# A change to a kernel

A Trainium2 kernel in raw Bass. Each change is traced through the code before it is run; then its result is given, and at the end why.

## The inputs

The reference program's inputs, by name, type and shape:

~~~text
x: float32 [4, 256, 256]
ctx_1024: float32 [4, 256, 128]
fside_BxSx2_0: float32 [4, 256, 2]
g_xattn: float32 [2]
g_ffn: float32 [2]
L0_xattn_in_proj_w: float32 [256, 128]
L0_xattn_conv_w: float32 [256, 1, 4]
L0_xattn_conv_b: float32 [256]
L0_xattn_x_proj_w: float32 [40, 256]
L0_xattn_dt_proj_w: float32 [256, 8]
L0_xattn_dt_proj_b: float32 [256]
L0_xattn_A_log: float32 [256, 16]
L0_xattn_D: float32 [256]
L0_ffn_gate_w: float32 [8, 256]
L0_ffn_gate_proj: float32 [8, 176, 256]
L0_ffn_up_proj: float32 [8, 176, 256]
L0_ffn_down_proj: float32 [8, 256, 176]
L1_xattn_Wq: float32 [256, 256]
L1_xattn_Wkv: float32 [128, 512]
L1_xattn_Wout: float32 [256, 256]
L1_xattn_bout: float32 [256]
L1_ffn_W_gate: float32 [16, 256]
L1_ffn_W_qkv: float32 [768, 256]
~~~

## The kernel

This version passes the check below. Parts that the changes do not touch are left out, as marked.

~~~python
from contextlib import ExitStack
import concourse.bass as bass
from concourse import mybir
F32 = mybir.dt.float32
BF16 = mybir.dt.bfloat16
I32 = mybir.dt.int32
ALU = mybir.AluOpType
ACT = mybir.ActivationFunctionType
AX = mybir.AxisListType
P = 128
B, L, C = 4, 256, 256
T = B * L // P
NT = B * L
# ... lines 14 to 18 left out
H1, D1 = 32, 8
H2, D2 = 16, 16
# ... lines 21 to 27 left out
RING = 4
BCR = 3
UNITS = 2 * B
# ... lines 31 to 34 left out
LAG = 2
# ... lines 36 to 39 left out
def flamingo_program(nc, d, out):
    ctx = ExitStack()
    with ctx:
        def sb(name, shape, dt=F32):
            return ctx.enter_context(nc.sbuf_tensor(name, shape, dt))
        sems = {}
        def S(name):
            if name not in sems:
                sems[name] = ctx.enter_context(nc.semaphore(name))
            return sems[name]
        x = sb("x", [P, T, C])
        xn = sb("xn", [P, T, C])
        xnT = sb("xnT", [P, 2, NT])
# ... lines 53 to 67 left out
        ident = sb("ident", [P, P])
# ... lines 69 to 86 left out
        va2 = sb("va2", [P, T, 32])
# ... lines 88 to 94 left out
        def at(o, shape, dt=F32, rows=P, row0=0):
# ... lines 96 to 110 left out
        WEIGHTS = DBU + 2048
# ... lines 112 to 139 left out
        parts = sb("parts", [P, 3, 2, NT], BF16)
# ... lines 141 to 149 left out
        PAIR = 2 * 16 * 256 // 2
        slot_at = [BCAT, PAIR, WEIGHTS, 0]
        assert BCAT + PAIR <= WEIGHTS
        Pb = [at(WEIGHTS + PAIR + 1024 * n, [4 * 256]) for n in range(4)]
# ... lines 154 to 169 left out
        mx = sb("mx", [P, 2, 2, 16])
# ... lines 171 to 174 left out
        mrow = sb("mrow", [48, 2, 256], BF16)
        rec = sb("rec", [P, T, 16])
        kt = [xn[:, 4 * h:4 * h + 4, :].rearrange("p t c -> p (t c)")[:, 0:4 * 147]
              .rearrange("p (t r) -> p t r", t=4) for h in range(2)]
        kb = sb("kb", [P, T, D2], BF16)
        qr, osb, attn = k1T, k2T, xn
# ... lines 181 to 190 left out
        psum = ctx.enter_context(nc.psum_tensor("psum", [P, 8, 512], F32))
        def bank(i, n=1):
            return psum[:, i:i + n, :].rearrange("p a b -> p (a b)")
# ... lines 194 to 198 left out
        def batch_of(u):
# ... lines 200 to 209 stand in the diff
            return 6 + (NF * q + NF - 1) % 2
# ... lines 211 to 219 left out
        def _(sp):
# ... lines 221 to 305 left out
            def load_k(u):
                k, b = 16 * half_of(u), batch_of(u)
                sp.dma_start(ks[u % RING][0:ROWS1, :, :],
                             kd.rearrange("h c a e t -> (c a e) h t")[:, k:k + 16, L * b:L * b + L])\
                  .then_inc(S(f"k_slot{u % RING}"), 16)
            def load_q(u):
                k, b = 16 * half_of(u), batch_of(u)
                for c in range(3):
                    sp.dma_start(qs[u % RING][24 * c:24 * c + 24, :, :],
                                 qd.rearrange("h a e t -> (a e) h t")[:, k:k + 16, L * b:L * b + L])\
                      .then_inc(S(f"q_slot{u % RING}"), 16)
# ... lines 317 to 319 left out
            def store_q(half, k):
                for c in range(3):
                    sp.wait_ge(S(f"q_parts{k}"), 3 * half + c + 1)
                    sp.dma_start(qd[16 * k:16 * k + 16, c, :, 512 * half:512 * half + 512],
# ... lines 324 to 330 stand in the diff
            sp.wait_ge(S("prod_ready"), SCANS)
# ... lines 332 to 351 left out
            load_q(3)
# ... lines 353 to 360 stand in the diff
                        store_q(1, 0)
                    load_q(u + LAG)
                    if u == LAG:
# ... lines 364 to 366 left out
            def store_q2(half):
                for k in range(2):
                    for c, name in enumerate(("q2_high", "q2_mid", "q2_low")):
                        sp.wait_ge(S(name), 2 * half + k + 1)
                        sp.dma_start(q2d[8 * k:8 * k + 8, c, :, 512 * half:512 * half + 512],
                                     parts[:, c, k, 512 * half:512 * half + 512]).then_inc(S("q2_stored"), 16)
                sp.wait_ge(S("q2_stored"), 96 * (half + 1))
            def load_q2(b):
                rows_of = q2d.rearrange("h a e t -> (a e) h t")[:, :, L * b:L * b + L]
                for r, n in ((0, 48), (48, 48), (96, 32)):
# ... lines 377 to 397 stand in the diff
            sp.wait_ge(S("stored"), 16 * (T // 2))
        @block.tensor
        def _(pe):
# ... lines 401 to 496 left out
            def turn_half(half, k, at, ready="xn2", turned="n2_turned"):
                for t in range(4 * half, 4 * half + 4):
                    if k == 0 and ready:
                        pe.wait_ge(S(ready), t + 1)
                    m = pe.transpose(psum[:, at, P * (t % 4):P * (t % 4) + P], xn[:, t, P * k:P * k + P], ident[:, :])
                m.then_inc(S(turned), 1)
# ... lines 503 to 525 left out
            def down(q, t):
                if t == 0:
                    pe.wait_ge(S("gu_done"), NF * (q + 1))
                for f in range(NF):
# ... lines 530 to 538 left out
                    m = pe.matmul(psum[:, down_bank(q), C * t:C * t + C],
                                  hid[:, f, L * (q % 2) + P * t:L * (q % 2) + P * t + P], downT[:, f, :],
# ... lines 541 to 567 stand in the diff
                                  xnT[:, kk, 512 * half:512 * half + 512], start=(kk == 0), stop=(kk == 1))
# ... lines 569 to 579 stand in the diff
# ... lines 580 to 618 left out
# ... lines 619 to 676 stand in the diff
                    for k in range(2):
                        pe.matmul(dst, xnT[:, k, P * t:P * t + P], wout[:, k, :], start=(k == 0), stop=False)
                    m = pe.matmul(dst, onesr[:, :], bout[:, :], start=False, stop=True)
                m.then_inc(S("proj1"), 1)
            def gate_logits(half, at):
                for t in range(4 * half, 4 * half + 4):
                    for k in range(2):
                        m = pe.matmul(psum[:, at, H2 * (t % 4):H2 * (t % 4) + H2], xnT[:, k, P * t:P * t + P],
                                      wg16[:, k, :], start=(k == 0), stop=(k == 1))
                m.then_inc(S("gate_logit"), 1)
            def q2_half(half, k, at):
                for kk in range(2):
                    m = pe.matmul(bank(at), wqkv[:, kk, P * k:P * k + P], xnT[:, kk, 512 * half:512 * half + 512],
                                  start=(kk == 0), stop=(kk == 1))
                m.then_inc(S("q2_proj"), 1)
            def keys_values(t, at):
                for kk in range(2):
                    m = pe.matmul(bank(at), xnT[:, kk, P * t:P * t + P], wqkv[:, kk, C:3 * C],
                                  start=(kk == 0), stop=(kk == 1))
                m.then_inc(S("kv_proj"), 1)
            def turn_keys(half, at):
                pe.wait_ge(S("kt_ready"), half + 1)
                for t in range(4):
# ... lines 700 to 736 stand in the diff
                        pe.wait_ge(S("m_copied1"), 2)
                    if job == 1:
                        pe.wait_ge(S("n2_out"), 3)
                    if job == 2:
                        pe.wait_ge(S("n2_out"), 4)
                    if job > 2:
                        pe.wait_ge(S("q_out"), 4 + job - 2)
# ... lines 744 to 747 left out
            def probs1(u, g, kt, at):
                for j in range(4):
                    m = pe.matmul(psum[:, at + j // 2, 256 * (j % 2):256 * (j % 2) + 256],
                                  ks[u % RING][0:ROWS1 + 3, 4 * g + j, P * kt:P * kt + P],
                                  qs[u % RING][0:ROWS1 + 3, 4 * g + j, :], start=True, stop=True)
                return m
# ... lines 754 to 801 stand in the diff
                for j in range(2):
                    h = 4 * g + 2 * jj + j
# ... lines 804 to 808 left out
            def probs2(b, g, kt, at):
                q0 = P * kt
                n = 256 - q0
                for jj in range(2):
# ... lines 813 to 816 left out
                    pe.matmul(o, kx2[:, L * b + q0:L * b + q0 + P], qx2[b][:, h:h + 2, q0:256],
                              start=False, stop=False, skip_group_check=True)
# ... lines 819 to 825 stand in the diff
            def done(ins, c):
                ins.then_inc(S(f"q_parts{k}"), 1)
                eng.wait_ge(S(f"q_parts{k}"), count + c + 1)
            if n == 0:
                eng.wait_ge(S("k_stored"), 288)
                eng.wait_ge(S("q_out"), 4 * half + 2 * k + 2)
# ... lines 832 to 849 left out
        def _(act):
# ... lines 851 to 855 left out
            def rstd_half(half, n=2):
                hs = slice(4 * half, 4 * half + 4)
                act.wait_ge(S(f"mv{n}"), half + 1)
                link(act.activation(lnv[:, hs], mv[:, hs, 1], ACT.Ln, bias=consts[:, 0:1]))
                act.activation(rstd[:, hs], lnv[:, hs], ACT.Exp, scale=-0.5).then_inc(S(f"rstd{n}"), 1)
            def turned_out(half, k, at):
                act.wait_ge(S("n2_turned"), 2 * half + k + 1)
                act.activation(xnT[:, k, 512 * half:512 * half + 512], bank(at), ACT.Copy).then_inc(S("n2_out"), 1)
            def q_out(half, n, k, at):
                act.wait_ge(S("q_proj"), 4 * half + 2 * k + n + 1)
                if half == n == k == 0:
# ... lines 867 to 877 stand in the diff
# ... lines 878 to 1099 left out
            for f in range(NF):
# ... lines 1101 to 1104 left out
                    second_weight(3)
# ... lines 1106 to 1147 stand in the diff
                act.activation(gt[:, hs, :], gt[:, hs, :], ACT.Exp).then_inc(S("gexp"), 1)
            def keys_out(half, at):
                act.wait_ge(S("ks_turned"), half + 1)
# ... lines 1151 to 1178 stand in the diff
            def link(ins):
# ... lines 1180 to 1260 left out
            for i in range(1, SCANS):
# ... lines 1262 to 1266 left out
                if q >= 0:
                    for f in weighed.get(p, ()):
# ... lines 1269 to 1279 stand in the diff
                    pool.tensor_copy(o[:, :, 0:16], mb[:, :, :])
                    link(pool.tensor_tensor(mr[:, :, :], mr[:, :, :], mb[:, :, :], ALU.subtract))
# ... lines 1282 to 1302 stand in the diff
                pool.tensor_copy(parts[:, 1, k, hs], qr[:, k, hs]).then_inc(S("q2_mid"), 1)
                pool.wait_ge(S("q2_mid"), 2 * half + k + 1)
                pool.tensor_tensor(parts[:, 2, k, hs], qr[:, k, hs], parts[:, 1, k, hs], ALU.subtract)\
# ... lines 1306 to 1315 stand in the diff
            def link(ins):
# ... lines 1317 to 1394 left out
                v.scalar_tensor_tensor(xs, bank(down_bank(q)), tg[:, 2:3], xs, ALU.mult, ALU.add).then_inc(S("x2"), 1)
            def residual(n, turned, banks, gate, name, t0=0):
                for c in range(n):
                    v.wait_ge(S(turned), t0 // 2 + c + 1)
                    xs = x[:, t0 + 2 * c:t0 + 2 * c + 2, :].rearrange("p a b -> p (a b)")
                    v.scalar_tensor_tensor(xs, bank(banks[c]), tg[:, gate:gate + 1], xs, ALU.mult, ALU.add)\
                     .then_inc(S(name), 1)
# ... lines 1402 to 1412 left out
            def half_stats(half, n=2, t0=0):
                for t in range(max(4 * half, t0), 4 * half + 4):
                    last = tile_stats(t, n)
                link(last)
                for t in range(4 * half, 4 * half + 4):
                    last = v.bn_aggr(mv[:, t, :], stats[:, t, :])
                last.then_inc(S(f"mv{n}"), 1)
            def half_apply(half, n=2):
                v.wait_ge(S(f"rstd{n}"), half + 1)
# ... lines 1422 to 1437 stand in the diff
                hs = slice(2 * q, 2 * q + 2)
# ... lines 1439 to 1516 left out
            for f in range(NF):
# ... lines 1518 to 1522 left out
                if f == 2:
                    for t in (4, 5):
# ... lines 1525 to 1556 stand in the diff
                v.tensor_copy(gl[:, hs, :], psum[:, at, 0:4 * H2].rearrange("p (t e) -> p t e", t=4))\
                 .then_inc(S("gl_read"), 1)
                v.wait_ge(S("gl_read"), half + 1)
# ... lines 1560 to 1562 left out
            def best_weight(half):
                hs = slice(4 * half, 4 * half + 4)
# ... lines 1565 to 1577 stand in the diff
                g4 = kvp[:, t % 2, :].rearrange("p (s h e) -> p s h e", s=2, h=H2)
                v.wait_ge(S("kv_proj"), t + 1)
                v.tensor_tensor(g4, bank(at).rearrange("p (s h e) -> p s h e", s=2, h=H2),
                                gi[:, t, :].unsqueeze(1).unsqueeze(3).to_broadcast([P, 2, H2, D2]), ALU.mult)\
                 .then_inc(S("kv_read"), 1)
                v.wait_ge(S("kv_read"), t + 1)
# ... lines 1584 to 1587 left out
            def key_stack(half):
# ... lines 1589 to 1591 left out
                for c in range(3):
# ... lines 1593 to 1597 left out
                    for a in range(3):
                        r = D2 * (3 * c + a)
                        v.tensor_copy(kt[half][:, :, r:r + D2], src)
# ... lines 1601 to 1665 stand in the diff
    import concourse.bacc as bacc
# ... lines 1667 to 1738 left out
~~~

## The check

Each version is built for the chip and then run in the instruction-level simulator with its race detector on. The run must end, and the outputs must be finite and agree with the reference within bounds. A version can fail by a data race, a semaphore race, a deadlock, NaN or inf, wrong values, a read of memory that it has not written, or a refusal by the build. The simulator fills memory that was never written with NaN and refuses most reads of bytes that still belong to an earlier tile.

## Change 1, to the kernel above

~~~diff
--- before.py
+++ after.py
@@ -200,10 +200,29 @@
             return 2 * (u // 4) + u % 2
         def half_of(u):
             return u // 2 % 2
-        def m_loaded(tag, u):
-            return 48 * (u // RING + 1 if tag == "1" else UNITS // RING + 1)
+        def m_loaded(u):
+            return 48 * (u // RING + 1)
         ctx_jobs_of = {2: (0,), 3: (1,), 4: (2, 3), 5: (4, 5), 6: (6, 7), 7: (8, 9)}
         unit_after = {1: 2, 2: 3, 4: 4, 5: 5, 7: 6, 8: 7}
+        maxima_at = {(v, i): range(16 * v + 2 * i, 16 * v + 2 * i + 2) for v in range(LAG, UNITS) for i in range(8)}
+        for v, s, i0, counts in ((8, 9, 1, (2, 3, 3, 3, 3, 2)), (9, 10, 0, (2,) * 8), (10, 12, 2, (4,) * 4),
+                                 (11, 13, 0, (6, 4, 4, 2))):
+            for c in range(len(counts)):
+                n = 16 * v + sum(counts[:c])
+                maxima_at[s, i0 + c] = range(n, n + counts[c])
+        prob_of = {s: s - LAG for s in range(LAG, UNITS + LAG)}
+        prob_of.update({11: 8, 12: 9, 13: 10, 14: 11})
+        turn_at = {(v + 1, 1): v for v in range(1, UNITS)}
+        turn_at.update({(10, 1): 8, (11, 1): 9, (12, 7): 10, (13, 6): 11})
+        STEPS = range(LAG, 16)
+        def value_at(s, i):
+            if i == 0:
+                return 4 * prob_of[s - 1] + 3 if s - 1 in prob_of else None
+            return 4 * prob_of[s] + i // 2 - 1 if i % 2 == 0 and s in prob_of else None
+        def half_at(s):
+            return 0 if s < 8 else 1
+        def side_place(s, i):
+            return (0, 8 * (s - 8) + i) if s < 11 else (1, 8 * (s - 11) + i - 1)
         def y_bank(q):
             return 4 + q % 2
         def down_bank(q):
@@ -324,7 +343,7 @@
                                  parts[:, c, k, 512 * half:512 * half + 512]).then_inc(S("q_stored"), 16)
                 sp.wait_ge(S("q_stored"), 48 * (2 * half + k + 1))
             def load_m(u):
-                sp.wait_ge(S("m_copied1"), u + 1)
+                sp.wait_ge(S("m_copied"), u + 1)
                 for c in range(3):
                     sp.dma_start(qs[u % RING][ROWS1 + c:ROWS1 + 1 + c, :, :], mrow[16 * c:16 * c + 16, u % 2, :])\
                       .then_inc(S(f"m_slot{u % RING}"), 16)
@@ -353,8 +372,8 @@
             load_m(1)
             for u in range(LAG, UNITS):
                 if u + LAG < UNITS:
-                    sp.wait_ge(S("lt1"), 8 * (u - LAG + 1))
-                    sp.wait_ge(S("logit1"), 16 * (u - LAG + 1))
+                    sp.wait_ge(S("lt"), 8 * (u - LAG + 1))
+                    sp.wait_ge(S("logit"), 16 * (u - LAG + 1))
                     load_k(u + LAG)
                     if u == LAG:
                         load_m(u)
@@ -377,21 +396,17 @@
                     sp.dma_start(qs2[b][r:r + n, :, :], rows_of[0:n]).then_inc(S(f"q_slot{b}"), 16)
                 sp.dma_start(qx2[b][0:16, :, :], rows_of[32:48]).then_inc(S(f"q_slot{b}"), 16)
             def load_m2(b):
-                sp.wait_ge(S("m_copied2"), b + 1)
+                sp.wait_ge(S("m_copied"), UNITS + b + 1)
                 for c in range(3):
                     sp.dma_start(qx2[b][16 + c:17 + c, :, :], mrow[16 * c:16 * c + 16, b % 2, :])\
                       .then_inc(S(f"m_slot{b}"), 16)
-            store_q2(0)
-            for b in range(2):
-                sp.wait_ge(S("lt1"), 8 * (b + RING + 1))
-                load_q2(b)
-            load_m2(0)
-            store_q2(1)
-            for b in range(2, B):
-                sp.wait_ge(S("lt1"), 8 * (b + RING + 1))
-                load_q2(b)
-            for b in range(1, B):
-                load_m2(b)
+            for half in range(2):
+                store_q2(half)
+                for b in (2 * half, 2 * half + 1):
+                    sp.wait_ge(S("lt"), 8 * (b + RING + 1))
+                    load_q2(b)
+                for b in (2 * half, 2 * half + 1):
+                    load_m2(b)
             for t in range(T // 2):
                 sp.wait_ge(S("fin_ready"), t + 1)
                 sp.dma_start(ot[:, 2 * t:2 * t + 2, :], x[:, 2 * t:2 * t + 2, :]).then_inc(S("stored"), 16)
@@ -541,27 +556,29 @@
                                   start=(f == 0), stop=(f == NF - 1))
                 if t:
                     m.then_inc(S("down"), 1)
-            def some_maxima(tag, maxima, s, i, jj, at=0):
-                n = 16 * s + 2 * i + jj
+            def maxima(n):
+                u, i, jj = n // 16, n % 16 // 2, n % 2
+                if n % 16 == 0:
+                    (ready1(u) if u < UNITS else ready2(u - UNITS))
                 if n >= 2:
-                    pe.wait_ge(S("max" + tag), n - 1)
-                maxima(s, i, jj, at).then_inc(S("logit" + tag), 1)
+                    pe.wait_ge(S("max"), n - 1)
+                (maxima1(u, i, jj) if u < UNITS else maxima2(u - UNITS, i, jj)).then_inc(S("logit"), 1)
             def ready1(u):
                 pe.wait_ge(S(f"k_slot{u % RING}"), 16 + 16 * (u // RING + 1))
                 pe.wait_ge(S(f"q_slot{u % RING}"), 48 * (u // RING + 1))
-            def maxima1(u, i, jj, at):
+            def maxima1(u, i, jj):
                 qt, g = i // 4, i % 4
                 for j in range(2):
                     h = 4 * g + 2 * jj + j
-                    m = pe.matmul(psum[:, at + jj, 256 * j:256 * j + 256],
+                    m = pe.matmul(psum[:, jj, 256 * j:256 * j + 256],
                                   qs[u % RING][0:ROWS1, h, P * qt:P * qt + P],
                                   ks[u % RING][0:ROWS1, h, :], start=True, stop=True)
                 return m
-            def turn_m(u, at, tag="1"):
-                pe.wait_ge(S("m_parts" + tag), u + 1)
+            def turn_m(u, at):
+                pe.wait_ge(S("m_parts"), u + 1)
                 for qt in range(2):
                     m = pe.transpose(psum[0:48, at, P * qt:P * qt + P], m3[:, u % 2, qt, :], ident[:, :])
-                m.then_inc(S("m_turned" + tag), 1)
+                m.then_inc(S("m_turned"), 1)
             def q_half(half, n, k, at):
                 for kk in range(2):
                     m = pe.matmul(bank(at), (wq1, wq2)[n][:, kk, P * k:P * k + P],
@@ -569,11 +586,8 @@
                 m.then_inc(S("q_proj"), 1)
             def early_maxima(n):
                 if n == 0:
-                    ready1(0)
                     pe.wait_ge(S("q_out"), 4)
-                if n == 16:
-                    ready1(1)
-                some_maxima("1", maxima1, n // 16, n % 16 // 2, n % 2)
+                maxima(n)
             pe.wait_ge(S("ld_moe"), 64)
             pe.wait_ge(S("ld_down"), 16)
             for q in range(3):
@@ -619,58 +633,43 @@
             for t in range(2):
                 down(3, t)
             pe.wait_ge(S("ld_heads"), 32)
-            def attention(tag, units, first, slots_ready, maxima, probs, values, side):
-                for s in range(first, units + LAG + 1):
-                    for i in range(8):
-                        if s < units:
-                            if i == 0:
-                                slots_ready(s)
-                            some_maxima(tag, maxima, s, i, 0)
-                        if i == 1 and 1 <= s <= units:
-                            if s > LAG + 1:
-                                pe.wait_ge(S("o_norm" + tag), 2 * (s - LAG - 1))
-                            if tag == "1" and s == LAG + 1:
-                                pe.wait_ge(S("q_out"), 8)
-                            if tag == "1" and s == LAG:
-                                pe.wait_ge(S("x2"), 4)
-                            turn_m(s - 1, 7, tag)
-                        u = s - LAG
-                        if 0 <= u < units:
-                            n = 8 * u + i
-                            if i == 0:
-                                pe.wait_ge(S(f"m_slot{u % RING}"), m_loaded(tag, u))
-                            if n >= 2:
-                                pe.wait_ge(S("prob" + tag), n - 1)
-                            probs(u, i // 2, i % 2, 2 + 2 * (i % 2)).then_inc(S("lt" + tag), 1)
-                        if s < units:
-                            some_maxima(tag, maxima, s, i, 1)
-                        if i % 2 == 0:
-                            G = 4 * u + i // 2 - 1
-                            if 0 <= G < 4 * units:
-                                pe.wait_ge(S("prob" + tag), 2 * G + 2)
-                                if G:
-                                    pe.wait_ge(S("o_copied" + tag), G)
-                                for kt in range(2):
-                                    q0 = P * kt if tag == "2" else 0
-                                    for j in range(4):
-                                        m = pe.matmul(psum[32 * j:32 * j + 32, 6, q0:256], values(G, kt, j),
-                                                      Pb[2 * (G % 2) + kt][:, (256 - q0) * j:(256 - q0) * (j + 1)],
-                                                      start=(kt == 0), stop=(kt == 1), skip_group_check=True,
-                                                      tile_position=(0, 32 * j))
-                                m.then_inc(S("o_sum" + tag), 1)
-                        if i in (2, 4) and 0 <= u - 1 < units:
-                            qt = i // 2 - 1
-                            pe.wait_ge(S("o_copied" + tag), 4 * u)
-                            pe.wait_ge(S("m_copied" + tag), min(s, units))
-                            if qt or u >= 2:
-                                pe.wait_ge(S("o_norm" + tag), 2 * (u - 1) + qt)
-                            for g in range(4):
-                                m = pe.transpose(psum[:, 7, P * g:P * g + P],
-                                                 osb[:, (u - 1) % 2, 256 * g + P * qt:256 * g + P * qt + P],
-                                                 ident[:, :])
-                            m.then_inc(S("o_turned" + tag), 1)
-                        if side:
-                            side(s, i)
+            def weighed_values(G):
+                u = G // 4
+                pe.wait_ge(S("prob"), 2 * G + 2)
+                if G:
+                    pe.wait_ge(S("o_copied"), G)
+                for kt in range(2):
+                    q0 = P * kt if u >= UNITS else 0
+                    for j in range(4):
+                        v = values1(G, kt, j) if u < UNITS else va2[:, 2 * (u - UNITS) + kt, :]
+                        m = pe.matmul(psum[32 * j:32 * j + 32, 6, q0:256], v,
+                                      Pb[2 * (G % 2) + kt][:, (256 - q0) * j:(256 - q0) * (j + 1)],
+                                      start=(kt == 0), stop=(kt == 1), skip_group_check=True,
+                                      tile_position=(0, 32 * j))
+                m.then_inc(S("o_sum"), 1)
+            def turn_values(s, u, qt):
+                pe.wait_ge(S("o_copied"), 4 * u + 4)
+                pe.wait_ge(S("m_copied"), {9: 8, 10: 9, 12: 10, 13: 11, 14: 12, 15: 12}.get(s, s))
+                if u or qt:
+                    pe.wait_ge(S("o_norm"), 2 * u + qt)
+                for g in range(4):
+                    m = pe.transpose(psum[:, 7, P * g:P * g + P], osb[:, u % 2, 256 * g + P * qt:256 * g + P * qt + P],
+                                     ident[:, :])
+                m.then_inc(S("o_turned"), 1)
+            def turn_maxima(s, u):
+                if s == LAG:
+                    pe.wait_ge(S("x2"), 4)
+                elif s == LAG + 1:
+                    pe.wait_ge(S("q_out"), 8)
+                else:
+                    pe.wait_ge(S("o_norm"), {10: 14, 11: 16, 12: 18, 13: 20}.get(s, 2 * (s - LAG - 1)))
+                if s == 7:
+                    pe.wait_ge(S("a_out0"), 2)
+                if s == 8:
+                    pe.wait_ge(S("x3"), 2)
+                if s == 11:
+                    pe.wait_ge(S("a_out1"), 2)
+                turn_m(u, 7)
             def project(half, c, at):
                 for t in range(4 * half + 2 * c, 4 * half + 2 * c + 2):
                     dst = psum[:, at, C * (t % 2):C * (t % 2) + C]
@@ -700,37 +699,53 @@
                     pe.transpose(psum[:, at, P * t:P * t + P], kt[half][:, t, 0:P], ident[:, :])
                     m = pe.transpose(psum[0:19, at + 1, P * t:P * t + P], kt[half][:, t, P:P + 19], ident[:, :])
                 m.then_inc(S("ks_turned"), 1)
-            def side1(s, i):
-                j = 8 * (s - UNITS) + i
-                if j in (-3, -2):
-                    if j == -3:
-                        pe.wait_ge(S("o_norm1"), 2 * (UNITS - 3))
-                    else:
-                        pe.wait_ge(S("a_out0"), 1)
-                    turn_half(0, j + 3, 7, None, "a_turned")
-                if j == 0:
-                    pe.wait_ge(S("max1"), 16 * UNITS)
+            def side(s, i):
+                half, p = side_place(s, i)
+                if (s, i) in ((6, 6), (10, 6)):
+                    pe.wait_ge(S("o_norm"), 8 * (half_at(s) + 1))
+                    turn_half(half_at(s), 0, 7, None, "a_turned")
+                if (s, i) in ((6, 7), (10, 7)):
+                    pe.wait_ge(S(f"a_out{half_at(s)}"), 1)
+                    turn_half(half_at(s), 1, 7, None, "a_turned")
+                if (s, i) == (7, 6):
+                    pe.wait_ge(S("o_norm"), 10)
                     pe.wait_ge(S("a_out0"), 2)
+                    project(0, 0, 7)
+                if (s, i) == (7, 7):
+                    pe.wait_ge(S("x3"), 1)
+                    project(0, 1, 7)
+                if (s, i) == (11, 0):
+                    pe.wait_ge(S("max"), 16 * 10)
+                    pe.wait_ge(S("a_out1"), 2)
                     for c in range(2):
-                        project(0, c, c)
-                if j == 6:
-                    pe.wait_ge(S("x3"), 2)
+                        project(1, c, c)
+                if p == 2:
+                    pe.wait_ge(S("max"), 16 * (UNITS + 2 * half))
+                    pe.wait_ge(S("x3"), 2 * half + 2)
                     for k in range(2):
-                        turn_half(0, k, k, "xn3", "n3_turned")
-                if j == 7:
-                    pe.wait_ge(S("n3_out0"), 2)
-                    gate_logits(0, 1)
-                    q2_half(0, 0, 0)
-                if j == 8:
-                    pe.wait_ge(S("gl_read"), 1)
-                    q2_half(0, 1, 1)
-                if 9 <= j < 13:
-                    t = j - 9
-                    if t < 2:
-                        pe.wait_ge(S("q2_read"), t + 1)
-                    else:
-                        pe.wait_ge(S("kv_read"), t - 1)
-                    keys_values(t, t % 2)
+                        turn_half(half, k, k, "xn3", "n3_turned")
+                if p == 3:
+                    pe.wait_ge(S(f"n3_out{half}"), 2)
+                    gate_logits(half, 1)
+                    q2_half(half, 0, 0)
+                if p == 4:
+                    pe.wait_ge(S("gl_read"), half + 1)
+                    q2_half(half, 1, 1)
+                if p == 5:
+                    for n in range(2):
+                        pe.wait_ge(S("q2_read"), 2 * half + n + 1)
+                        keys_values(4 * half + n, n)
+                if p == 6:
+                    for n in range(2):
+                        pe.wait_ge(S("kv_read"), 4 * half + n + 1)
+                        keys_values(4 * half + n + 2, n)
+                if p == 8:
+                    pe.wait_ge(S("kv_read"), 4 * half + 4)
+                    turn_keys(half, 0)
+                job = 8 * (s - LAG) + i - 3
+                if 0 <= job < 6:
+                    if job == 0:
+                        pe.wait_ge(S("m_copied"), 2)
                 job = 8 * (s - LAG) + i - 3
                 if 0 <= job < 6:
                     if job == 0:
@@ -754,48 +769,10 @@
             def values1(G, kt, j):
                 h = (2 * batch_of(G // 4) + kt) * H1 + 16 * half_of(G // 4) + 4 * (G % 4) + j
                 return vflat[:, V1 * h:V1 * h + 32]
-            attention("1", UNITS, LAG, ready1, maxima1, probs1,
-                      values1,
-                      side1)
-            pe.wait_ge(S("kv_read"), 4)
-            turn_keys(0, 0)
-            pe.wait_ge(S("o_norm1"), 2 * UNITS)
-            pe.wait_ge(S("prob1"), 8 * UNITS)
-            for k in range(2):
-                turn_half(1, k, 2 + k, None, "a_turned")
-            def side2(s, i):
-                j = 8 * s + i
-                if j == 1:
-                    pe.wait_ge(S("a_out1"), 2)
-                    for c in range(2):
-                        project(1, c, 2 + c)
-                if j == 6:
-                    for k in range(2):
-                        turn_half(1, k, 4 + k, "xn3", "n3_turned")
-                if j == 7:
-                    pe.wait_ge(S("n3_out1"), 2)
-                    pe.wait_ge(S("x3"), 4)
-                    gate_logits(1, 2)
-                    q2_half(1, 0, 3)
-                if j == 8:
-                    q2_half(1, 1, 4)
-                if 9 <= j < 13:
-                    t = j - 5
-                    if t == 5:
-                        pe.wait_ge(S("gl_read"), 2)
-                    if t > 5:
-                        pe.wait_ge(S("kv_read"), t - 1)
-                    keys_values(t, 5 - 3 * (t % 2))
-                if j == 14:
-                    pe.wait_ge(S("q2_read"), 4)
-                    turn_keys(1, 3)
-                if j == 15:
-                    pe.wait_ge(S("ks_out"), 4)
-                    pe.wait_ge(S("kv_read"), T)
             def ready2(b):
                 pe.wait_ge(S("ks_out"), 2 * (b // 2) + 2)
                 pe.wait_ge(S(f"q_slot{b}"), 48 * (UNITS // RING) + 64)
-            def maxima2(b, i, jj, at):
+            def maxima2(b, i, jj):
                 qt, g = i // 4, i % 4
                 n = P * (qt + 1)
                 o = psum[:, jj, 0:2 * n]
@@ -819,7 +796,32 @@
                     m = pe.matmul(o.rearrange("p (j k) -> p j k", j=2)[:, :, 0:P], identb[:, :], maskB[:, :, 0:P],
                                   start=False, stop=True, skip_group_check=True)
                 return m
-            attention("2", B, 0, ready2, maxima2, probs2, lambda G, kt, j: va2[:, 2 * (G // 4) + kt, :], side2)
+            for s in STEPS:
+                now = prob_of.get(s)
+                for i in range(8):
+                    turns = maxima_at.get((s, i), ())
+                    for n in turns[:(len(turns) + 1) // 2]:
+                        maxima(n)
+                    if (s, i) in turn_at:
+                        turn_maxima(s, turn_at[s, i])
+                    if now is not None:
+                        n = 8 * now + i
+                        if i == 0:
+                            pe.wait_ge(S(f"m_slot{now % RING}"), m_loaded(now))
+                        if n >= 2:
+                            pe.wait_ge(S("prob"), n - 1)
+                        if now < UNITS:
+                            m = probs1(now, i // 2, i % 2, 2 + 2 * (i % 2))
+                        else:
+                            m = probs2(now - UNITS, i // 2, i % 2, 2 + 2 * (i % 2))
+                        m.then_inc(S("lt"), 1)
+                    for n in turns[(len(turns) + 1) // 2:]:
+                        maxima(n)
+                    if value_at(s, i) is not None:
+                        weighed_values(value_at(s, i))
+                    if i in (2, 4) and s - 1 in prob_of:
+                        turn_values(s, prob_of[s - 1], i // 2 - 1)
+                    side(s, i)
         def rotate_step(eng, step, half, k, n):
             hs = slice(512 * half, 512 * half + 512)
             q, p2, count = qr[:, k, hs], tmpq_of[half][:, k, :], 3 * half
@@ -867,11 +869,11 @@
                     act.wait_ge(S("k_parts"), 6)
                 dst = tmpq_of[half][:, k, :] if n else qr[:, k, 512 * half:512 * half + 512]
                 act.activation(dst, bank(at), ACT.Copy).then_inc(S("q_out"), 1)
-            def m_out(u, tag, at):
-                act.wait_ge(S("m_turned" + tag), u + 1)
+            def m_out(u, at):
+                act.wait_ge(S("m_turned"), u + 1)
                 if u >= 2:
-                    act.wait_ge(S(f"m_slot{(u - 2) % RING}"), m_loaded(tag, u - 2))
-                act.activation(mrow[:, u % 2, :], psum[0:48, at, 0:256], ACT.Copy).then_inc(S("m_copied" + tag), 1)
+                    act.wait_ge(S(f"m_slot{(u - 2) % RING}"), m_loaded(u - 2))
+                act.activation(mrow[:, u % 2, :], psum[0:48, at, 0:256], ACT.Copy).then_inc(S("m_copied"), 1)
             def load(dst, name, s):
                 act.dma_start(dst, d[name]).then_inc(S(s), 16)
             load(convw, "convw", "ld_conv")
@@ -1106,42 +1108,8 @@
                 if f < 2:
                     q_out(0, f, 1, 2 + f)
             act.preload_act_table_set(LN_EXP)
-            m_out(0, "1", 5)
+            m_out(0, 5)
             rstd_half(1)
-            def attention(tag, units, first, scale, side):
-                for s in range(first, units + LAG + 1):
-                    u = s - LAG
-                    for i in range(8):
-                        if i == 1 and 1 <= s <= units:
-                            m_out(s - 1, tag, 7)
-                        if 0 <= u < units:
-                            n, g, kt = 8 * u + i, 4 * u + i // 2, i % 2
-                            act.wait_ge(S("lt" + tag), n + 1)
-                            if g >= 2:
-                                act.wait_ge(S("o_sum" + tag), g - 1)
-                            w2n = 512 - 256 * kt if tag == "2" else 512
-                            act.activation(Pb[2 * (g % 2) + kt][:, 0:2 * w2n].rearrange("p (a b) -> p a b", a=2),
-                                           psum[:, 2 + 2 * kt:4 + 2 * kt, 0:w2n], ACT.Exp, scale=scale)\
-                               .then_inc(S("prob" + tag), 1)
-                        G = 4 * u + i // 2 - 1
-                        if i % 2 == 0 and 0 <= G < 4 * units:
-                            act.wait_ge(S("o_sum" + tag), G + 1)
-                            if G >= 8 and G % 4 == 0:
-                                act.wait_ge(S("o_turned" + tag), 2 * (G // 4 - 1))
-                            act.activation(osb[:, G // 4 % 2, 256 * (G % 4):256 * (G % 4) + 256], psum[:, 6, 0:256],
-                                           ACT.Copy).then_inc(S("o_copied" + tag), 1)
-                        side(s, i)
-            def side1(s, i):
-                job = 8 * (s - LAG) + i - 3
-                if 0 <= job < 2:
-                    turned_out(1, job, 7)
-                if 2 <= job < 6:
-                    q_out(1, job % 2, (job - 2) // 2, 7)
-                j = 8 * (s - UNITS) + i
-                if j == 4:
-                    rstd_half(0, 3)
-                if j == 8:
-                    gate_exp(0)
             def gate_exp(half):
                 act.wait_ge(S("gdiff"), half + 1)
                 hs = slice(4 * half, 4 * half + 4)
@@ -1151,28 +1119,57 @@
                 hs = slice(512 * half, 512 * half + 512)
                 act.activation(ks2[:, hs], bank(at), ACT.Copy).then_inc(S("ks_out"), 1)
                 act.activation(kx2[:, hs], psum[0:19, at + 1, :], ACT.Copy).then_inc(S("ks_out"), 1)
-            def half_out(turned, at, done):
-                for k in range(2):
-                    act.wait_ge(S(turned), k + 3)
-                    act.activation(xnT[:, k, 512:1024], bank(at + k), ACT.Copy).then_inc(S(done), 1)
-            def side2(s, i):
-                j = 8 * s + i
-                if j == 4:
-                    rstd_half(1, 3)
-                if j == 6:
-                    half_out("n3_turned", 4, "n3_out1")
-                if j in (7, 8):
-                    k = j - 7
-                    act.wait_ge(S("q2_proj"), k + 3)
-                    act.activation(parts[:, 0, k, 512:1024], bank(3 + k), ACT.Copy).then_inc(S("q2_high"), 1)
-                if j == 8:
-                    gate_exp(1)
-                if j == 14:
-                    keys_out(1, 3)
-            attention("1", UNITS, LAG, float(D1) ** -0.5, side1)
-            keys_out(0, 0)
-            half_out("a_turned", 2, "a_out1")
-            attention("2", B, 0, float(D2) ** -0.5, side2)
+            def half_out(half, k, at, turned, done):
+                act.wait_ge(S(turned), 2 * half + k + 1)
+                act.activation(xnT[:, k, 512 * half:512 * half + 512], bank(at), ACT.Copy).then_inc(S(done), 1)
+            def q2_high(half, k, at):
+                if k == 0:
+                    act.wait_ge(S("q_stored"), 96 * (half + 1))
+                act.wait_ge(S("q2_proj"), 2 * half + k + 1)
+                act.activation(parts[:, 0, k, 512 * half:512 * half + 512], bank(at), ACT.Copy)\
+                   .then_inc(S("q2_high"), 1)
+            def side(s, i):
+                half, p = side_place(s, i)
+                if (s, i) in ((6, 6), (6, 7), (10, 6), (10, 7)):
+                    half_out(half_at(s), i - 6, 7, "a_turned", f"a_out{half_at(s)}")
+                if p == 0:
+                    rstd_half(half, 3)
+                if p == 2:
+                    for k in range(2):
+                        half_out(half, k, k, "n3_turned", f"n3_out{half}")
+                if p in (3, 4):
+                    q2_high(half, p - 3, p - 3)
+                if p == 4:
+                    gate_exp(half)
+                if p == 8:
+                    keys_out(half, 0)
+                job = 8 * (s - LAG) + i - 3
+                if 0 <= job < 2:
+                    turned_out(1, job, 7)
+                if 2 <= job < 6:
+                    q_out(1, job % 2, (job - 2) // 2, 7)
+            for s in STEPS:
+                now = prob_of.get(s)
+                for i in range(8):
+                    if (s, i) in turn_at:
+                        m_out(turn_at[s, i], 7)
+                    if now is not None:
+                        n, g, kt = 8 * now + i, 4 * now + i // 2, i % 2
+                        act.wait_ge(S("lt"), n + 1)
+                        if g >= 2:
+                            act.wait_ge(S("o_sum"), g - 1)
+                        wide = 512 - 256 * kt if now >= UNITS else 512
+                        act.activation(Pb[2 * (g % 2) + kt][:, 0:2 * wide].rearrange("p (a b) -> p a b", a=2),
+                                       psum[:, 2 + 2 * kt:4 + 2 * kt, 0:wide], ACT.Exp,
+                                       scale=float(D1 if now < UNITS else D2) ** -0.5).then_inc(S("prob"), 1)
+                    G = value_at(s, i)
+                    if G is not None:
+                        act.wait_ge(S("o_sum"), G + 1)
+                        if G >= 8 and G % 4 == 0:
+                            act.wait_ge(S("o_turned"), 2 * (G // 4 - 1))
+                        act.activation(osb[:, G // 4 % 2, 256 * (G % 4):256 * (G % 4) + 256], psum[:, 6, 0:256],
+                                       ACT.Copy).then_inc(S("o_copied"), 1)
+                    side(s, i)
         @block.gpsimd
         def _(pool):
             chain = [0]
@@ -1269,11 +1266,11 @@
                         weigh(NF * q + f)
             for f in weighed[8]:
                 weigh(2 * NF + f)
-            def maxima_parts(tag, first, last):
+            def maxima_parts(first, last):
                 for u in range(first, last):
-                    pool.wait_ge(S("max" + tag), 16 * (u + 1))
+                    pool.wait_ge(S("max"), 16 * (u + 1))
                     if u >= 2:
-                        pool.wait_ge(S("m_turned" + tag), u - 1)
+                        pool.wait_ge(S("m_turned"), u - 1)
                     o = m3[:, u % 2, :, :]
                     link(pool.tensor_scalar(mr[:, :, :], mx[:, u % 2, :, :], -1.0, 0.0, ALU.mult, ALU.add))
                     link(pool.tensor_copy(mb[:, :, :], mr[:, :, :]))
@@ -1282,21 +1279,21 @@
                     link(pool.tensor_copy(mb[:, :, :], mr[:, :, :]))
                     pool.tensor_copy(o[:, :, 16:32], mb[:, :, :])
                     pool.tensor_tensor(o[:, :, 32:48], mr[:, :, :], mb[:, :, :], ALU.subtract)\
-                        .then_inc(S("m_parts" + tag), 1)
-                    pool.wait_ge(S("m_parts" + tag), u + 1)
+                        .then_inc(S("m_parts"), 1)
+                    pool.wait_ge(S("m_parts"), u + 1)
             rotate(pool, link, 0, 1)
             for f in range(NF):
                 weigh(3 * NF + f)
             pool.wait_ge(S("q_parts1"), 3)
-            maxima_parts("1", 0, 2)
+            maxima_parts(0, 2)
             pool.wait_ge(S("rstd2"), 2)
             for t in range(4, 8):
                 pool.tensor_scalar(xn[:, t, :], x[:, t, :], mv[:, t, 0:1], rstd[:, t:t + 1],
                                    ALU.subtract, ALU.mult).then_inc(S("xn2"), 1)
             pool.wait_ge(S("xn2"), T)
-            maxima_parts("1", 2, 3)
+            maxima_parts(2, 3)
             rotate(pool, link, 1, 1)
-            maxima_parts("1", 3, UNITS)
+            maxima_parts(3, UNITS)
             def q2_parts(half, k):
                 hs = slice(512 * half, 512 * half + 512)
                 pool.wait_ge(S("q2_read"), 2 * half + k + 1)
@@ -1306,10 +1303,10 @@
                     .then_inc(S("q2_low"), 1)
             for k in range(2):
                 q2_parts(0, k)
-            maxima_parts("2", 0, 1)
+            maxima_parts(UNITS, UNITS + 2)
             for k in range(2):
                 q2_parts(1, k)
-            maxima_parts("2", 1, B)
+            maxima_parts(UNITS + 2, UNITS + B)
         @block.vector
         def _(v):
             chain = [0]
@@ -1422,16 +1419,16 @@
                 for t in range(4 * half, 4 * half + 4):
                     v.tensor_scalar(xn[:, t, :], x[:, t, :], mv[:, t, 0:1], rstd[:, t:t + 1],
                                     ALU.subtract, ALU.mult).then_inc(S(f"xn{n}"), 1)
-            def some_maxima(tag, s, i, jj, at=0):
+            def maxima(n):
+                u, i, jj = n // 16, n % 16 // 2, n % 2
                 qt, g = i // 4, i % 4
-                n = P * (qt + 1) if tag == "2" else 256
-                v.wait_ge(S("logit" + tag), 16 * s + 2 * i + jj + 1)
-                if s >= 2 and i == jj == 0:
-                    v.wait_ge(S("m_parts" + tag), s - 1)
+                w = P * (qt + 1) if u >= UNITS else 256
+                v.wait_ge(S("logit"), n + 1)
+                if u >= 2 and n % 16 == 0:
+                    v.wait_ge(S("m_parts"), u - 1)
                 h = 4 * g + 2 * jj
-                v.tensor_reduce(mx[:, s % 2, qt, h:h + 2],
-                                psum[:, at + jj, 0:2 * n].rearrange("p (j k) -> p j k", j=2),
-                                AX.X, ALU.max).then_inc(S("max" + tag), 1)
+                v.tensor_reduce(mx[:, u % 2, qt, h:h + 2], psum[:, jj, 0:2 * w].rearrange("p (j k) -> p j k", j=2),
+                                AX.X, ALU.max).then_inc(S("max"), 1)
             def choice(q, n):
                 return psum[:, y_bank(q), 2 * E * n:2 * E * n + 2 * E].rearrange("p (t e) -> p t e", t=2)
             def best_two(q, n):
@@ -1525,32 +1522,19 @@
                         tile_stats(t, 2)
                 if f >= MAX0:
                     for n in range(2 * (f - MAX0), 2 * (f - MAX0) + 2):
-                        some_maxima("1", n // 16, n % 16 // 2, n % 2)
+                        maxima(n)
             for n in range(16, 32):
-                some_maxima("1", n // 16, n % 16 // 2, n % 2)
+                maxima(n)
             second_residual(3)
             half_stats(1, 2, 6)
-            def attention(tag, units, first, finish, side):
-                for s in range(first, units + LAG + 1):
-                    u = s - LAG
-                    for i in range(8):
-                        if s < units:
-                            for jj in range(2):
-                                some_maxima(tag, s, i, jj)
-                        if i in (3, 5) and 0 <= u - 1 < units:
-                            finish(u - 1, (i - 3) // 2)
-                        side(s, i)
             def finish1(u, qt):
                 t, k = 2 * batch_of(u) + qt, half_of(u)
-                v.wait_ge(S("o_turned1"), 2 * u + qt + 1)
+                v.wait_ge(S("o_turned"), 2 * u + qt + 1)
                 o = bank(7).rearrange("p (h e) -> p h e", e=32)
                 link(v.reciprocal(rec[:, t, :], o[:, :, D1]))
                 v.tensor_tensor(attn[:, t, P * k:P * k + P].rearrange("p (h e) -> p h e", e=D1), o[:, :, 0:D1],
                                 rec[:, t, :].unsqueeze(2).to_broadcast([P, 16, D1]), ALU.mult)\
-                 .then_inc(S("o_norm1"), 1)
-            def half_out(half, k, at, turned, done):
-                v.wait_ge(S(turned), 2 * half + k + 1)
-                v.tensor_copy(xnT[:, k, 512 * half:512 * half + 512], bank(at)).then_inc(S(done), 1)
+                 .then_inc(S("o_norm"), 1)
             def best_head(half, at):
                 hs = slice(4 * half, 4 * half + 4)
                 v.wait_ge(S("gate_logit"), half + 1)
@@ -1565,13 +1549,8 @@
                 v.wait_ge(S("gexp"), half + 1)
                 link(v.tensor_reduce(gs[:, hs], gt[:, hs, :], AX.X, ALU.add))
                 link(v.reciprocal(gm[:, hs], gs[:, hs]))
-            def q2_high(half, k, at):
+            def q2_rest(half, k, at):
                 hs = slice(512 * half, 512 * half + 512)
-                v.wait_ge(S("q2_proj"), 2 * half + k + 1)
-                if half == k == 0:
-                    v.wait_ge(S("q_stored"), 192)
-                if half == 0:
-                    v.tensor_copy(parts[:, 0, k, hs], bank(at)).then_inc(S("q2_high"), 1)
                 v.wait_ge(S("q2_high"), 2 * half + k + 1)
                 v.tensor_tensor(qr[:, k, hs], bank(at), parts[:, 0, k, hs], ALU.subtract).then_inc(S("q2_read"), 1)
             def keys_values(t, at):
@@ -1601,65 +1580,50 @@
                     if c < 2:
                         link(v.tensor_tensor(key, key, kb[:, hs, :], ALU.subtract))
                 v.memset(kt[half][:, :, 144:147], 1.0).then_inc(S("kt_ready"), 1)
-            def side1(s, i):
-                if s == LAG and i == 7:
+            def side(s, i):
+                if (s, i) == (LAG, 7):
                     rotate(v, link, 1, 0)
-                j = 8 * (s - UNITS) + i
-                if j in (-3, -2):
-                    half_out(0, j + 3, 7, "a_turned", "a_out0")
-                if j == 1:
-                    residual(2, "proj1", (0, 1), 1, "x3", 0)
-                    half_stats(0, 3)
-                if j == 5:
-                    half_apply(0, 3)
-                if j == 6:
-                    for k in range(2):
-                        half_out(0, k, k, "n3_turned", "n3_out0")
-                if j == 7:
-                    best_head(0, 1)
-                    q2_high(0, 0, 0)
-                if j == 8:
-                    q2_high(0, 1, 1)
-                if j == 9:
-                    best_weight(0)
-                if 9 <= j < 13:
-                    keys_values(j - 9, (j - 9) % 2)
-                if j == 13:
-                    key_stack(0)
-            def side2(s, i):
-                j = 8 * s + i
-                if j == 2:
-                    residual(2, "proj1", (2, 3), 1, "x3", 4)
-                    half_stats(1, 3)
-                if j == 5:
-                    half_apply(1, 3)
-                if j == 7:
-                    best_head(1, 2)
-                    q2_high(1, 0, 3)
-                if j == 8:
-                    q2_high(1, 1, 4)
-                if j == 9:
-                    best_weight(1)
-                if 9 <= j < 13:
-                    t = j - 5
-                    keys_values(t, 5 - 3 * (t % 2))
-                if j == 13:
-                    key_stack(1)
-            attention("1", UNITS, LAG, finish1, side1)
+                half, p = side_place(s, i)
+                if (s, i) in ((7, 6), (7, 7)):
+                    residual(1, "proj1", (7,), 1, "x3", 2 * (i - 6))
+                if (s, i) == (11, 0):
+                    residual(2, "proj1", (0, 1), 1, "x3", 4)
+                if p == 0:
+                    half_stats(half, 3)
+                if p == 1:
+                    half_apply(half, 3)
+                if p == 3:
+                    best_head(half, 1)
+                if p in (3, 4):
+                    q2_rest(half, p - 3, p - 3)
+                if p == 5:
+                    best_weight(half)
+                if p in (5, 6):
+                    for n in range(2):
+                        keys_values(4 * half + 2 * (p - 5) + n, n)
+                if p == 7:
+                    key_stack(half)
             def finish2(b, qt):
                 t = 2 * b + qt
-                v.wait_ge(S("o_turned2"), t + 1)
+                v.wait_ge(S("o_turned"), 2 * UNITS + t + 1)
                 o = bank(7).rearrange("p (h e) -> p h e", e=32)
                 link(v.reciprocal(rec[:, t, :], o[:, :, D2]))
                 f = fin[:, t % 2, :]
                 v.tensor_tensor(f.rearrange("p (h e) -> p h e", e=D2), o[:, :, 0:D2],
                                 rec[:, t, :].unsqueeze(2).to_broadcast([P, H2, D2]), ALU.mult)\
-                 .then_inc(S("o_norm2"), 1)
-                v.wait_ge(S("o_norm2"), t + 1)
+                 .then_inc(S("o_norm"), 1)
+                v.wait_ge(S("o_norm"), 2 * UNITS + t + 1)
                 m = v.scalar_tensor_tensor(x[:, t, :], f, tg[:, 3:4], x[:, t, :], ALU.mult, ALU.add)
                 if t % 2:
                     m.then_inc(S("fin_ready"), 1)
-            attention("2", B, 0, finish2, side2)
+            for s in STEPS:
+                for i in range(8):
+                    for n in maxima_at.get((s, i), ()):
+                        maxima(n)
+                    if i in (3, 5) and s - 1 in prob_of:
+                        now, qt = prob_of[s - 1], (i - 3) // 2
+                        (finish1(now, qt) if now < UNITS else finish2(now - UNITS, qt))
+                    side(s, i)
 def kernel(**inputs):
     import ml_dtypes
     import numpy as np
~~~

### Trace

1. Hunks in order.
 - Helpers: `m_loaded(u)`, `maxima_at`, `prob_of`, `turn_at`, `STEPS`, `value_at`, `half_at`, `side_place`.
 - SP: `load_m` waits on `m_copied`; `lt1`/`logit1` become `lt`/`logit`; `load_m2` waits on `m_copied` at `UNITS + b + 1`; the stores and loads of the second attention run per half.
 - PE: `maxima(n)` over banks 0 and 1 on `max`/`logit`; `turn_m` on `m_parts`/`m_turned`; `weighed_values`, `turn_values`, `turn_maxima` on banks 6 and 7; one `side`; one step loop.
 - ACT: `m_out` increments `m_copied`; one `side`; one step loop writing `Pb` and `osb`.
 - Pool: `maxima_parts` on untagged names, ranges 0-2, 2-3, 3-8, 8-10, 10-12.
 - DVE: `maxima`, `finish1`, `finish2`, `q2_rest`, `side`, one loop on untagged names.

2. Tables. `UNITS` = 8. `prob_of` is 2..9 -> 0..7, then 11..14 -> 8..11, with no entry at 10. The maxima of unit 8 sit at step 9, i = 1..6, counts 2+3+3+3+3+2 = 16; unit 9 at step 10, 8 x 2; unit 10 at step 12, i = 2..5, 4 x 4; unit 11 at step 13, i = 0..3, 6+4+4+2 = 16. Each unit gets 16, in rising n, and PE and DVE walk the same table. `turn_at` turns units 1..7 at (v+1, 1), then 8, 9, 10, 11 at (10,1), (11,1), (12,7), (13,6). ACT's `m_out` uses the same table.

3. m slots: does `m_loaded(now)` match the DMA counts? Slot 0 receives `load_m(0)`, `load_m(4)`, `load_m2(0)`, each 3 x 16, so 48, 96, 144. `48 * (u // RING + 1)` gives 48, 96, 144 for units 0, 4, 8. For `q_slot{b}`, `ready2` asks 48*2 + 64 = 160, equal to two `load_q` plus four DMAs of `load_q2`. These counts agree.

4. Bank 7 around the first moved projection. At (6,6) PE waits `o_norm` 8; unit 3 is finished by DVE at (6,5). At (6,7) it waits `a_out0` 1, and at (7,1) `a_out0` 2, so ACT has read the bank. At (7,6) `o_norm` 10 covers `finish1(4, 1)`; `project(0, 0, 7)` raises `proj1` to 1 and `residual(1, ..., 0)` waits for 1. At (7,7) PE waits `x3` 1, and the residual with `t0=2` waits `proj1` 2. At (8,1) `x3` 2 precedes the next transpose. Ordered.

5. Bank 7 late. At (10,1) `o_norm` 14 covers unit 6; at (10,2) `m_copied` 9 covers `m_out(8)`; at (10,6) `o_norm` 16; at (11,1) `a_out1` 2. At (12,2) `m_copied` 10; (12,7) asks `o_norm` 18, reached by DVE at (12,5). At (13,6) 20. `finish2` waits `2 * UNITS + t + 1` = 17 for t = 0, matching sixteen earlier turns. These counts agree too.

6. Banks 0 and 1 in the side work. For half 0 at (8,2), `max` 128 covers all first-attention maxima. Gate logits in bank 1 are released by `gl_read` 1; bank 0 by `q2_read` 1; keys by `kv_read`; `turn_keys(0, 0)` at (9,0) by `ks_out` 2 inside `ready2(0)` before maxima 128. For half 1 at (11,0), `max` 160 covers units up to 9, and `x3` 4 follows `proj1` 3 and 4. Closed by those waits.

7. SP order. `load_m2(1)` waits `m_copied` 10, produced at (11,1), before `store_q2(1)`, whose `q2_high` comes at (11,4). `ready2(2)` is first needed at (12,2). PE needs `load_m2(0)` at (11,0), fed by `m_copied` 9 at (10,1). No cycle there. Where `ks2`, `qs2` and `qx2` are placed is left out, so overlap with live key slots cannot be judged from the print.

8. Renamed semaphores: is every reader renamed as well? `S(name)` creates a semaphore on first use, so a leftover old name would build as a new counter starting unincremented. `m_out` now ends `.then_inc(S("m_copied"), 1)`. The former increment was `.then_inc(S("m_copied" + tag), 1)`, with tag "1" giving `m_copied1`; that line is deleted.

9. Readers of `m_copied1`. SP's `load_m` changed. The two PE uses in the old attention went. PE's old job block remains: the hunk headed `-700,37 +699,53` ends on three context lines, `job = 8 * (s - LAG) + i - 3`, `if 0 <= job < 6:` and `if job == 0:`. These are old lines 734 to 736. Old line 737, printed in the kernel straight after the stretch that stands in the diff, is `pe.wait_ge(S("m_copied1"), 2)`. The next hunk starts at old line 754, so line 737 is untouched.

10. Could the added lines replace it? The plus lines end with their own copy: `job = ...`, `if 0 <= job < 6:`, `if job == 0:`, `pe.wait_ge(S("m_copied"), 2)`. The context copy follows in the same `side`, so the new function holds both. The offsets confirm this: -1 before the hunk, +16 within it, and 769 - 754 = 15 at the next. The old body is therefore retained with its old wait.

11. Trip to that wait. `STEPS` starts at s = 2. At (2,0) PE does maxima 32, waits `m_slot0` 48, runs probs and does maxima 33. At (2,1) it waits `x2` 4 and `m_parts` 2 and turns unit 1. ACT copies it, making `m_copied` 2. At (2,3), job = 8*0 + 3 - 3 = 0. The wait on `m_copied` 2 passes. The next block computes job 0 again and waits `m_copied1` >= 2. No printed instruction increments that name. The only early copies are `m_out(0, 5)` and `m_out(1, 7)`, both on `m_copied`; an increment under the old name in the left-out stretches is unlikely, since `m_out` is the sole writer of `mrow` shown.

12. Consequence. PE stops inside (2,3). ACT's `side(2, 3)` calls `turned_out(1, 0, 7)` and waits `n2_turned` 3, which PE's job 0 would raise. DVE waits `logit` for the maxima of i = 4, and Pool waits `max` 48 in `maxima_parts(2, 3)`. SP waits `lt` 8, but only n = 0..3 were issued. All engines stay parked. The Trainium skill on hangs names exactly this class: an unsatisfiable semaphore wait.

13. Other renames, briefly. `max1`, `prob1`, `o_norm1`, `o_sum1`, `lt1` and `logit1` have no printed survivor. Nothing printed before (2,3) lacks a producer.

14. Weighing. The stale `m_copied1` wait is met on every schedule, at the third index slot of the first step, before any moved projection or second-attention work. Possible memory overlaps in unprinted placements would come much later. The forecast is that the kernel will hang with PE stuck on a semaphore nobody increments.

Verdict before the run: it deadlocks (chance of passing: 3 in 100).

### Result

The version deadlocked.

~~~text
DeadlockException: Deadlock detected!
simulate(): machine quiescent with 14 timeline(s) still parked — deadlock:
  Core 0: PE is stuck at I-1319 (EventSemaphore, just before kernel.py:516): m_copied1 (Sem185) is 0 and must be >= 2. Nothing found on this core adds to it.
  Core 0: ACT is stuck at I-3824 (Activation, kernel.py:865): n2_turned (Sem176) is 2 and must be >= 3. PE I-1326 (Matmult, kernel.py:516) would add 1, but comes 4 instructions after I-1319, where PE is stuck; 1 more instruction would add to it.
  Core 0: PL is stuck at I-4631 (EventSemaphore, just before kernel.py:12
~~~

## Trying a fix

Steps 8 to 11 found this fault: line 516 of the message is the retained wait on `m_copied1` >= 2, whose count stays 0, while `m_out` raises `m_copied`. ACT's `n2_turned` 2 of 3 is the unissued job 0 turn. The repair drops the duplicated header and stale wait.

~~~diff
--- before.py
+++ after.py
@@ -747,8 +747,4 @@
                     if job == 0:
                         pe.wait_ge(S("m_copied"), 2)
-                job = 8 * (s - LAG) + i - 3
-                if 0 <= job < 6:
-                    if job == 0:
-                        pe.wait_ge(S("m_copied1"), 2)
                     if job == 1:
                         pe.wait_ge(S("n2_out"), 3)
~~~

`m_out(1, 7)` brings `m_copied` to 2 at (2,1), so job 0 at (2,3) can go on and still writes bank 7 only after ACT read it. The printed bank and slot waits of later steps close. The main risk is a second fault hidden so far: `keys_out(0, 0)` now runs at (9,0), beside unit 7's last reads, and the placements of `ks2` and `qx2` are left out. A pass is likelier than not. Chance of passing: 77 in 100.

The patched version passed the check.

The pass confirms the cause and shows no second fault; the version was not run on a chip. The patch cures the fault and gives up nothing of the change. The try misreads one number: "line 516 of the message is the retained wait". The message puts that wait "just before kernel.py:516", and 516 is the transpose in `turn_half`. The feared overlap from `keys_out(0, 0)` rested on left-out placements, and the check found none.

## Why change 1 failed

The deciding rule comes from the code and the message: a wait for at least a count needs a producer on the same semaphore, and `S(name)` gives a leftover old name a fresh counter instead of an error. Before the change, the tag "1" in `m_out` made the name that the job block waited on. The ordering once given by that name is still enforced by the wait on `m_copied`. A chip would hang too: the Trainium skill's page on debugging hangs lists unsatisfiable semaphore waits as a cause (not run).

The trace in hindsight. The forecast of a hang was right. Steps 9 to 11 decided it: the hunk boundary, the doubled header, and the wait reached at s = 2, i = 3.

Step 9 is false in "The two PE uses in the old attention went": that function printed one, `pe.wait_ge(S("m_copied" + tag), min(s, units))`. Step 14 is false in "at the third index slot of the first step": i = 3 is the fourth slot.

Step 11's remark on left-out stretches was a guess, and the message settles it, since it found nothing that adds to `m_copied1`. Step 12's ACT wait for 3 is confirmed; its Pool wait is cut off in the message. Step 7 left open where `ks2`, `qs2` and `qx2` lie. The patched version keeps that placement and passed the check.

To carry over. When a change renames semaphores and moves a block, join the added lines to the context lines after them: look for a doubled header and for a surviving wait on an old name that nothing increments any more.
